# A change to a kernel

A Trainium2 kernel in raw Bass. Each change is traced through the code before it is run; then its result is given, and at the end why.

## The reference

~~~python
import numpy as np
import jax
import jax.numpy as jnp
def _softmax(x, axis=-1):
    return jax.nn.softmax(x, axis=axis)
def _gelu(x):
    return jax.nn.gelu(x, approximate=True)
def _silu(x):
    return jax.nn.silu(x)
def _sigmoid(x):
    return jax.nn.sigmoid(x)
def _layernorm(x, axis=-1, eps=1e-05):
    m = jnp.mean(x, axis=axis, keepdims=True)
    v = jnp.var(x, axis=axis, keepdims=True)
    return (x - m) / jnp.sqrt(v + eps)
def _scatter_add(tgt, idx, src, axis=0):
    return tgt.at[idx].add(src)
def _segment_sum(src, seg, n):
    return jax.ops.segment_sum(src, seg, n)
kernel_name = 'mk_rec_standalone_d1_rec_r8_7e6605'
def setup_inputs(seed: int=0):
    np.random.seed(seed)
    _w = jnp.asarray
    def _rec_inputs():
        import jax
        import jax.numpy as jnp
        _rk = jax.random.key(seed)
        r_emb_inputs = 7.22013e-05 + 1.00017 * jax.random.normal(jax.random.fold_in(_rk, 1), (2048, 16, 256), jnp.float32)
        return r_emb_inputs
    r_emb_inputs = _rec_inputs()
    def _L0_rec_setup():
        import jax, jax.numpy as jnp
        import numpy as np
        NUM_FIELDS = 16
        EMBED = 256
        BATCH = 256
        NUM_PAIRS = NUM_FIELDS * (NUM_FIELDS - 1) // 2
        key = jax.random.key(seed)
        k1, k2, k3 = jax.random.split(key, 3)
        emb_inputs = jax.random.normal(k1, (BATCH, NUM_FIELDS, EMBED), dtype=jnp.float32)
        bound = 1.0 / np.sqrt(NUM_PAIRS)
        weight = jax.random.uniform(k2, (NUM_PAIRS, EMBED, EMBED), dtype=jnp.float32, minval=-bound, maxval=bound)
        bias = jax.random.uniform(k3, (NUM_PAIRS, EMBED), dtype=jnp.float32, minval=-bound, maxval=bound)
        return {'emb_inputs': emb_inputs, 'weight': weight, 'bias': bias}
    _L0_rec_all = _L0_rec_setup()
    _L0_rec_in = {k: v for k, v in _L0_rec_all.items() if k in ('weight', 'bias')}
    del _L0_rec_all
    return {'r_emb_inputs': r_emb_inputs, 'L0_rec_weight': _L0_rec_in['weight'], 'L0_rec_bias': _L0_rec_in['bias']}
def reference(r_emb_inputs, L0_rec_weight, L0_rec_bias):
    import jax
    import jax.numpy as jnp
    def _L0_rec_ref(emb_inputs, weight, bias):
        import jax, jax.numpy as jnp
        import numpy as np
        NUM_FIELDS = 16
        EMBED = 256
        BATCH = 256
        NUM_PAIRS = NUM_FIELDS * (NUM_FIELDS - 1) // 2
        row_idx, col_idx = np.triu_indices(NUM_FIELDS, k=1)
        p = emb_inputs[:, row_idx]
        q = emb_inputs[:, col_idx]
        out = jnp.einsum('bpe,pef->bpf', p, weight) * q + bias
        return out
    y = _L0_rec_ref(r_emb_inputs, L0_rec_weight, L0_rec_bias)
    return y
_drawn_inputs = setup_inputs
def setup_inputs(seed=0):
    import zlib
    import numpy as np
    out = dict(_drawn_inputs(seed))
    spreads = {}
    factors = {}
    for name, (base, spread) in spreads.items():
        noise = np.random.default_rng([zlib.crc32(name.encode()), seed]).standard_normal(out[name].shape)
        drawn = base * np.exp(spread * noise) if base else spread * noise
        out[name] = jnp.asarray(drawn.astype(out[name].dtype))
    for name, factor in factors.items():
        out[name] = (out[name] * factor).astype(out[name].dtype)
    return out
~~~

## The kernel

This version passes the check below. Lines that stand in the diff are not repeated here, as marked.

~~~python
from contextlib import ExitStack
import concourse.bass as bass
from concourse import mybir
F32 = mybir.dt.float32
F32R = mybir.dt.float32r
ALU = mybir.AluOpType
ACTF = mybir.ActivationFunctionType
P = 128
FIELDS = 16
EMBED = 256
BATCH = 2048
PAIRS = FIELDS * (FIELDS - 1) // 2
BLOCKS = 2
COLS = BATCH // BLOCKS
# ... lines 15 to 220 stand in the diff
    from concourse.bass_utils import run_bass_kernel_spmd
# ... lines 222 to 233 stand in the diff
    result = run_bass_kernel_spmd(nc, [arrays], core_ids=[0]).results[0]["out"]
    return np.ascontiguousarray(result.transpose(2, 0, 1))
~~~

## The check

Each version is built for the chip and then run in the instruction-level simulator with its race detector on. The run must end, and the outputs must be finite and agree with the reference within bounds. A version can fail by a data race, a semaphore race, a deadlock, NaN or inf, wrong values, a read of memory that it has not written, or a refusal by the build. The simulator fills memory that was never written with NaN and refuses most reads of bytes that still belong to an earlier tile.

## Change 1, to the kernel above

~~~diff
--- before.py
+++ after.py
@@ -15,206 +15,602 @@
 CHUNKS = EMBED // P
 BANK = 512
 TILES = COLS // BANK
-SLOTS = 4
-STAGES = 6
-WBUFS = 3
+SLOTS = FIELDS - 1
+STAGES = 3
+WARMERS = 20
 HI, LO = 0, 1
+PRODUCTS = ((HI, HI), (HI, LO), (LO, HI))
 ROWS = FIELDS - 1
-WARMERS = 20
+SHORTEST = 5
+A11, A12, A22, A21 = 0, 1, 2, 3
+PLAIN_BLOCK = ((A11, A12), (A21, A22))
+S1, S2, S3, S4 = 3, 4, 5, 6
+T1, T2, T3, T4 = 0, 1, 2, 3
+R1, C11_BANK, P5_BANK = 0, 2, 3
 class Unit:
-    def __init__(self, n, blk, i, j, row):
-        self.n, self.blk, self.i, self.j, self.row = n, blk, i, j, row
+    def __init__(self, n, blk, i, j):
+        self.n, self.blk, self.i, self.j = n, blk, i, j
         self.pair = i * (2 * FIELDS - 1 - i) // 2 + j - i - 1
-        self.first = j == FIELDS - 1
+class Turn:
+    def __init__(self, row, k, plain, strassen):
+        self.row, self.k, self.plain, self.strassen = row, k, plain, strassen
+        self.first = k == 0
+        self.last = False
+        self.after = None
+        self.before = None
+        self.period = None
+    def starts(self):
+        return self.after.strassen if self.after else None
 FIRST_FACTORS = [FIELDS - 3, FIELDS - 2] + list(range(FIELDS - 4, -1, -1))
 START = FIRST_FACTORS[0]
 def row_field(row):
     return FIRST_FACTORS[row % ROWS]
-def all_units():
-    units = []
+def periods(row):
+    pairs = FIELDS - 1 - row_field(row)
+    return (pairs - 1) // 2 if pairs >= SHORTEST else 0
+def all_turns():
+    turns, plain, strassen = [], 0, 0
     for row in range(BLOCKS * ROWS):
-        i = row_field(row)
-        for j in range(FIELDS - 1, i, -1):
-            units.append(Unit(len(units), row // ROWS, i, j, row))
-    return units
-UNITS = all_units()
-FIRST_OF_ROW = [u.n for u in UNITS if u.first]
-LAST_OF_ROW = [n - 1 for n in FIRST_OF_ROW[1:]] + [len(UNITS) - 1]
-LAST_USE = {u.j: u.n for u in UNITS if u.blk == 0}
-SPLIT_AT = {(LAST_OF_ROW if row in (1, ROWS, ROWS + 1) else FIRST_OF_ROW)[row - 1]: row
-            for row in range(1, BLOCKS * ROWS)}
-OUTS = CHUNKS * len(UNITS)
-def pieces(o):
-    if o < OUTS - 1:
-        return [(o, slice(0, COLS))]
-    return [(o + t, slice(BANK * t, BANK * (t + 1))) for t in range(TILES)]
+        blk, i = row // ROWS, row_field(row)
+        seconds = list(range(FIELDS - 1, i, -1))
+        leads = len(seconds) - 2 * periods(row)
+        k = 0
+        while seconds:
+            s = None
+            if k >= leads:
+                s = Unit(strassen, blk, i, seconds.pop(0))
+                strassen += 1
+            turn = Turn(row, k, Unit(plain, blk, i, seconds.pop(0)), s)
+            plain += 1
+            turn.period = k - leads if s else None
+            if turns:
+                turn.before = turns[-1]
+                if k > 0:
+                    turns[-1].after = turn
+            turns.append(turn)
+            k += 1
+        turns[-1].last = True
+    return turns
+TURNS = all_turns()
+PLAIN = [t.plain for t in TURNS]
+STRASSEN = [t.strassen for t in TURNS if t.strassen]
+PLACE = {(u.blk, u.i, u.j): (kind, u.n) for kind, units in (("plain", PLAIN), ("strassen", STRASSEN)) for u in units}
+TROWS = [row for row in range(BLOCKS * ROWS) if periods(row)]
+PREPARE = 3
+END_OF_ROW = {t.row: t for t in TURNS if t.last}
+def slot_of(f):
+    return max(f - 1, 0)
+def late_raw(row):
+    return row % ROWS == 0 or row_field(row) == 0
+def splits_next(turn):
+    row = turn.row + 1
+    if row == BLOCKS * ROWS:
+        return False
+    if not periods(turn.row):
+        return turn.last if row % ROWS == 1 else turn.first
+    return turn.period == (3 if late_raw(row) else 0)
+def finishes_split(turn):
+    return splits_next(turn.before) if turn.period else (splits_next(turn) and turn.strassen is None)
+def next_has_t(turn):
+    return turn.last and turn.row + 1 < BLOCKS * ROWS and periods(turn.row + 1) > 0
 def interaction_kernel(nc, xt, wt, bt, out):
     with ExitStack() as ctx:
         def sbuf(name, shape, dtype):
             return ctx.enter_context(nc.sbuf_tensor(name, shape, dtype))
         def sem(name):
             return ctx.enter_context(nc.semaphore(name))
-        fields = sbuf("fields", [P, FIELDS, CHUNKS, COLS], F32)
+        fields = sbuf("fields", [P, SLOTS, CHUNKS, COLS], F32)
         x_split = sbuf("x_split", [P, 2, 2, CHUNKS, COLS], F32R)
-        w_raw = sbuf("w_raw", [P, WBUFS, CHUNKS, EMBED], F32)
-        w_split = sbuf("w_split", [P, WBUFS, 2, CHUNKS, EMBED], F32R)
+        t_raw = sbuf("t_raw", [P, 2, BANK], F32)
+        t_split = sbuf("t_split", [P, 2, 4, BANK], F32R)
+        w_raw = sbuf("w_raw", [P, 2, 4, P], F32)
+        w_plain = sbuf("w_plain", [P, 2, 2, 4, P], F32R)
+        ws_raw = sbuf("ws_raw", [P, 2, 4, P], F32)
+        s_raw = sbuf("s_raw", [P, 3, P], F32)
+        w_strassen = sbuf("w_strassen", [P, 2, 7, P], F32R)
         biases = sbuf("biases", [P, PAIRS * CHUNKS], F32)
         staged = sbuf("staged", [P, STAGES, COLS], F32)
-        zeros = sbuf("zeros", [P, BANK], F32R)
-        sums = ctx.enter_context(nc.psum_tensor("sums", [P, SLOTS, COLS], F32))
-        field_landed = [sem(f"field_landed_{f}") for f in range(FIELDS)]
+        c11 = sbuf("c11", [P, BANK], F32)
+        c21 = sbuf("c21", [P, BANK], F32)
+        c12 = sbuf("c12", [P, 2, BANK], F32)
+        c22 = sbuf("c22", [P, 2, BANK], F32)
+        sums = ctx.enter_context(nc.psum_tensor("sums", [P, CHUNKS, COLS], F32))
+        parts = ctx.enter_context(nc.psum_tensor("parts", [P, 4, BANK], F32))
+        slot_landed = [sem(f"slot_landed_{f}") for f in range(SLOTS)]
         first_landed = [sem(f"first_landed_{t}") for t in range(TILES)]
-        w_landed = [sem(f"w_landed_{b}") for b in range(WBUFS)]
+        w_landed = [sem(f"w_landed_{b}") for b in range(2)]
+        ws_landed = [sem(f"ws_landed_{b}") for b in range(2)]
         bias_landed = sem("bias_landed")
         zeroed = sem("zeroed")
+        x_hi_ready = sem("x_hi_ready")
+        x_lo_ready = sem("x_lo_ready")
+        t_summed = sem("t_summed")
+        t_hi_ready = sem("t_hi_ready")
+        t_lo_ready = sem("t_lo_ready")
         w_hi_ready = sem("w_hi_ready")
         w_lo_ready = sem("w_lo_ready")
-        x_hi_ready = sem("x_hi_ready")
-        x_lo_ready = sem("x_lo_ready")
-        matmul_done = sem("matmul_done")
+        s_summed = sem("s_summed")
+        a11_hi_ready = sem("a11_hi_ready")
+        a11_lo_ready = sem("a11_lo_ready")
+        a12_hi_ready = sem("a12_hi_ready")
+        a12_lo_ready = sem("a12_lo_ready")
+        s123_hi_ready = sem("s123_hi_ready")
+        s123_lo_ready = sem("s123_lo_ready")
+        s4_hi_ready = sem("s4_hi_ready")
+        s4_lo_ready = sem("s4_lo_ready")
+        plain_done = sem("plain_done")
+        chain_done = sem("chain_done")
+        side_done = sem("side_done")
+        copied = sem("copied")
+        c22_added = sem("c22_added")
+        c12_added = sem("c12_added")
         multiplied = sem("multiplied")
+        s_multiplied = sem("s_multiplied")
         biased = sem("biased")
+        s_biased = sem("s_biased")
         stored = [sem(f"stored_{s}") for s in range(STAGES)]
+        c11_stored = sem("c11_stored")
+        c21_stored = sem("c21_stored")
+        c12_stored = [sem(f"c12_stored_{b}") for b in range(2)]
+        c22_stored = [sem(f"c22_stored_{b}") for b in range(2)]
         x_cols = xt.rearrange("n (c p) b -> p n c b", p=P)
         out_cols = out.rearrange("n (c p) b -> p n c b", p=P)
         def tile(t):
             return slice(BANK * t, BANK * (t + 1))
         def block_cols(blk):
             return slice(COLS * blk, COLS * (blk + 1))
+        def block_tile(blk, t):
+            return slice(COLS * blk + BANK * t, COLS * blk + BANK * (t + 1))
+        def wait_second(engine, u):
+            slot = slot_of(u.j)
+            if u.j == 1:
+                engine.wait_ge(slot_landed[slot], 16 * (3 * u.blk + 3))
+            elif u.j != START:
+                engine.wait_ge(slot_landed[slot], 16 * (u.blk + 1))
+            elif u.blk > 0:
+                engine.wait_ge(slot_landed[slot], 16 * u.blk)
         block = ctx.enter_context(nc.Block())
         @block.sync
         def _(sp):
             def load_weights(n):
-                if n >= WBUFS:
-                    sp.wait_ge(w_lo_ready, n - WBUFS + 1)
-                sp.dma_start(w_raw[:, n % WBUFS], wt[:, UNITS[n].pair]).then_inc(w_landed[n % WBUFS], 16)
+                if n >= 2:
+                    sp.wait_ge(w_lo_ready, n - 1)
+                sp.dma_start(w_raw[:, n % 2], wt[:, PLAIN[n].pair]).then_inc(w_landed[n % 2], 16)
+            def load_strassen_weights(n):
+                if n >= 2:
+                    sp.wait_ge(a12_lo_ready, n - 1)
+                    sp.wait_ge(s4_lo_ready, n - 1)
+                sp.dma_start(ws_raw[:, n % 2], wt[:, STRASSEN[n].pair]).then_inc(ws_landed[n % 2], 16)
             def load_field(blk, f):
-                if blk == 1 and f > 0:
-                    sp.wait_ge(multiplied, CHUNKS * (LAST_USE[f] + 1))
-                if blk == 1 and f == 0:
-                    sp.wait_ge(x_lo_ready, TILES * ROWS)
-                sp.dma_start(fields[:, f], x_cols[:, f, :, block_cols(blk)]).then_inc(field_landed[f], 16)
-            def store(n):
-                u = UNITS[n]
-                for m in range(CHUNKS):
-                    o = CHUNKS * n + m
-                    for piece, cols in pieces(o):
-                        sp.wait_ge(biased, piece + 1)
-                        sp.dma_start(out_cols[:, u.pair, m, block_cols(u.blk)][:, cols], staged[:, o % STAGES, cols]
-                                     ).then_inc(stored[o % STAGES], 16)
+                if blk == 1:
+                    kind, n = PLACE[0, 0, f]
+                    if kind == "plain":
+                        sp.wait_ge(multiplied, CHUNKS * (n + 1))
+                    else:
+                        sp.wait_ge(s_multiplied, 4 * (n + 1))
+                sp.dma_start(fields[:, slot_of(f)], x_cols[:, f, :, block_cols(blk)]
+                             ).then_inc(slot_landed[slot_of(f)], 16)
+            def load_in_turn(row, f):
+                sp.wait_ge(t_summed, 4 * (TROWS.index(row) + 1))
+                sp.dma_start(fields[:, slot_of(f)], x_cols[:, f, :, block_cols(row // ROWS)]
+                             ).then_inc(slot_landed[slot_of(f)], 16)
+            def store_plain(u, m):
+                o = CHUNKS * u.n + m
+                sp.wait_ge(biased, o + 1)
+                sp.dma_start(out_cols[:, u.pair, m, block_cols(u.blk)], staged[:, o % STAGES]
+                             ).then_inc(stored[o % STAGES], 16)
+            def store_early(u):
+                sp.wait_ge(s_biased, 4 * u.n + 1)
+                sp.dma_start(out_cols[:, u.pair, 0, block_tile(u.blk, 0)], c11[:]).then_inc(c11_stored, 16)
+                sp.wait_ge(s_biased, 4 * u.n + 2)
+                sp.dma_start(out_cols[:, u.pair, 1, block_tile(u.blk, 0)], c21[:]).then_inc(c21_stored, 16)
+                sp.wait_ge(s_biased, 4 * u.n + 3)
+                sp.dma_start(out_cols[:, u.pair, 1, block_tile(u.blk, 1)], c22[:, u.n % 2]
+                             ).then_inc(c22_stored[u.n % 2], 16)
+            def store_late(turn):
+                store_plain(turn.plain, 1)
+                u = turn.strassen
+                if u:
+                    sp.wait_ge(s_biased, 4 * u.n + 4)
+                    sp.dma_start(out_cols[:, u.pair, 0, block_tile(u.blk, 1)], c12[:, u.n % 2]
+                                 ).then_inc(c12_stored[u.n % 2], 16)
             load_weights(0)
             for t in range(TILES):
-                sp.dma_start(fields[:, START, :, tile(t)], x_cols[:, START, :, tile(t)]
+                sp.dma_start(fields[:, slot_of(START), :, tile(t)], x_cols[:, START, :, tile(t)]
                              ).then_inc(first_landed[t], 16)
             load_weights(1)
             load_field(0, FIELDS - 1)
             load_field(0, FIELDS - 2)
             sp.dma_start(biases[:], bt).then_inc(bias_landed, 16)
-            load_weights(2)
             load_field(0, FIRST_FACTORS[2])
-            for u in UNITS:
-                n = u.n
-                if u.first and 1 <= u.row % ROWS < ROWS - 2:
-                    load_field(u.blk, row_field(u.row + 2))
-                if n + WBUFS < len(UNITS):
-                    load_weights(n + WBUFS)
-                store(n)
-                if u.blk == 0 and u.i == 0 and u.j >= FIRST_FACTORS[2]:
-                    load_field(1, u.j)
-            for s in range(STAGES):
-                stores = sum(len(pieces(o)) for o in range(s, OUTS, STAGES))
-                sp.wait_ge(stored[s], 16 * stores)
+            for turn in TURNS:
+                row, u, s = turn.row, turn.plain, turn.strassen
+                if u.n + 2 < len(PLAIN):
+                    load_weights(u.n + 2)
+                if turn.before:
+                    store_late(turn.before)
+                if turn is TURNS[1]:
+                    load_strassen_weights(0)
+                    load_strassen_weights(1)
+                if s and s.n + 2 < len(STRASSEN):
+                    load_strassen_weights(s.n + 2)
+                if turn.first and 1 <= row % ROWS < ROWS - 3:
+                    load_field(row // ROWS, row_field(row + 2))
+                if turn.k == 1 and row_field(row) == 1:
+                    load_in_turn(row, 0)
+                if turn.k == 1 and row_field(row) == 0:
+                    load_in_turn(row, 1)
+                store_plain(u, 0)
+                if s:
+                    store_early(s)
+                if row == ROWS - 1 and turn.before.row == row:
+                    for done in (turn.before.strassen, turn.before.plain):
+                        if done and done.j >= FIRST_FACTORS[2]:
+                            load_field(1, done.j)
+            store_late(TURNS[-1])
+            for o in range(STAGES):
+                sp.wait_ge(stored[o], 16 * len(range(o, CHUNKS * len(PLAIN), STAGES)))
+            sp.wait_ge(c11_stored, 16 * len(STRASSEN))
+            sp.wait_ge(c21_stored, 16 * len(STRASSEN))
+            for b in range(2):
+                sp.wait_ge(c12_stored[b], 16 * len(STRASSEN[b::2]))
+                sp.wait_ge(c22_stored[b], 16 * len(STRASSEN[b::2]))
         @block.tensor
         def _(pe):
+            def plain(turn, m, t):
+                u = turn.plain
+                if m == 0 and t == 0:
+                    pe.wait_ge(w_lo_ready, u.n + 1)
+                if t == 0 and u.n > 0:
+                    pe.wait_ge(multiplied, CHUNKS * (u.n - 1) + m + 1)
+                if turn.first and m == 0:
+                    pe.wait_ge(x_lo_ready, TILES * turn.row + t + 1)
+                for c in range(CHUNKS):
+                    for w, x in PRODUCTS:
+                        mm = pe.matmul(sums[:, m, tile(t)], w_plain[:, u.n % 2, w, PLAIN_BLOCK[m][c]],
+                                       x_split[:, turn.row % 2, x, c, tile(t)],
+                                       start=(c == 0 and w == HI and x == HI), stop=(c == CHUNKS - 1 and w == LO))
+                if t == TILES - 1:
+                    mm.then_inc(plain_done, 1)
+            def product(bank, weights, samples, opens, closes, done):
+                for w, x in PRODUCTS:
+                    mm = pe.matmul(parts[:, bank], w_strassen[:, w, weights], samples(x),
+                                   start=(opens and w == HI and x == HI), stop=(closes and w == LO),
+                                   skip_group_check=True)
+                mm.then_inc(done, 1)
+            def t_part(k):
+                return lambda x: t_split[:, x, k]
+            def x_part(row, c, t):
+                return lambda x: x_split[:, row % 2, x, c, tile(t)]
+            def first_product(s, row):
+                pe.wait_ge(a11_lo_ready, s.n + 1)
+                if s.n >= 2:
+                    pe.wait_ge(s_multiplied, 4 * (s.n - 2) + 2)
+                product(R1 + s.n % 2, A11, x_part(row, 0, 0), True, False, chain_done)
             pe.wait_ge(zeroed, 1)
             for _ in range(WARMERS):
-                pe.matmul(sums[:, SLOTS - 1, tile(0)], zeros[:, 0:P], zeros[:], start=True, stop=True)
-            for u in UNITS:
-                pe.wait_ge(w_hi_ready, u.n + 1)
-                pe.wait_ge(w_lo_ready, u.n + 1)
-                for m in range(CHUNKS):
-                    o = CHUNKS * u.n + m
-                    if o >= SLOTS:
-                        pe.wait_ge(multiplied, o - SLOTS + 1)
-                    for t in range(TILES):
-                        if u.first and m == 0:
-                            pe.wait_ge(x_hi_ready, TILES * u.row + t + 1)
-                            pe.wait_ge(x_lo_ready, TILES * u.row + t + 1)
-                        for c in range(CHUNKS):
-                            for w, x in ((HI, HI), (HI, LO), (LO, HI)):
-                                mm = pe.matmul(sums[:, o % SLOTS, tile(t)],
-                                               w_split[:, u.n % WBUFS, w, c, P * m:P * (m + 1)],
-                                               x_split[:, u.row % 2, x, c, tile(t)],
-                                               start=(c == 0 and w == HI and x == HI),
-                                               stop=(c == CHUNKS - 1 and w == LO))
-                        if t == TILES - 1 or len(pieces(o)) > 1:
-                            mm.then_inc(matmul_done, 1)
+                pe.matmul(parts[:, C11_BANK], t_split[:, HI, 0, 0:P], t_split[:, HI, 0], start=True, stop=True)
+            for turn in TURNS:
+                row, s = turn.row, turn.strassen
+                coming = turn.starts()
+                if s is None:
+                    plain(turn, 0, 0)
+                    plain(turn, 0, 1)
+                    plain(turn, 1, 0)
+                    if coming:
+                        first_product(coming, row)
+                    plain(turn, 1, 1)
+                    continue
+                chain = R1 + s.n % 2
+                t_rows = TROWS.index(row)
+                plain(turn, 0, 0)
+                pe.wait_ge(s123_lo_ready, s.n + 1)
+                if turn.period == 0:
+                    pe.wait_ge(t_lo_ready, 4 * t_rows + 1)
+                pe.wait_ge(copied, 3 * s.n + 1)
+                product(chain, S2, t_part(T2), False, False, chain_done)
+                plain(turn, 1, 0)
+                if turn.period == 0:
+                    pe.wait_ge(t_lo_ready, 4 * t_rows + 2)
+                if s.n > 0:
+                    pe.wait_ge(c12_added, s.n)
+                product(P5_BANK, S1, t_part(T1), True, False, side_done)
+                if turn.period == 0:
+                    pe.wait_ge(t_lo_ready, 4 * t_rows + 3)
+                pe.wait_ge(copied, 3 * s.n + 2)
+                product(chain, S3, t_part(T3), False, False, chain_done)
+                plain(turn, 0, 1)
+                pe.wait_ge(a12_lo_ready, s.n + 1)
+                product(C11_BANK, A12, x_part(row, 1, 0), False, True, side_done)
+                if turn.period == 0:
+                    pe.wait_ge(t_lo_ready, 4 * t_rows + 4)
+                pe.wait_ge(copied, 3 * s.n + 3)
+                product(chain, A22, t_part(T4), False, True, chain_done)
+                if coming:
+                    first_product(coming, row)
+                plain(turn, 1, 1)
+                pe.wait_ge(s4_lo_ready, s.n + 1)
+                pe.wait_ge(c22_added, s.n + 1)
+                product(P5_BANK, S4, x_part(row, 1, 1), False, True, side_done)
         @block.scalar
         def _(act):
-            def split_weights(n):
-                act.wait_ge(w_landed[n % WBUFS], 16 * (n // WBUFS + 1))
-                if n >= WBUFS:
-                    act.wait_ge(matmul_done, CHUNKS * (n - WBUFS + 1))
-                nc.scalar.copy(w_split[:, n % WBUFS, HI], w_raw[:, n % WBUFS]).then_inc(w_hi_ready, 1)
-            def split_row(row):
+            def round_weights(n):
+                act.wait_ge(w_landed[n % 2], 16 * (n // 2 + 1))
+                if n >= 2:
+                    act.wait_ge(plain_done, CHUNKS * (n - 1))
+                nc.scalar.copy(w_plain[:, n % 2, HI], w_raw[:, n % 2]).then_inc(w_hi_ready, 1)
+            def round_a11(n):
+                act.wait_ge(ws_landed[n % 2], 16 * (n // 2 + 1))
+                if n > 0:
+                    act.wait_ge(chain_done, 4 * (n - 1) + 1)
+                nc.scalar.copy(w_strassen[:, HI, A11], ws_raw[:, n % 2, A11]).then_inc(a11_hi_ready, 1)
+            def round_a12(n):
+                if n > 0:
+                    act.wait_ge(chain_done, 4 * n)
+                nc.scalar.copy(w_strassen[:, HI, A12:A22 + 1], ws_raw[:, n % 2, A12:A22 + 1]).then_inc(a12_hi_ready, 1)
+            def round_s4(n):
+                act.wait_ge(s_summed, 4 * (n + 1))
+                if n > 0:
+                    act.wait_ge(side_done, 3 * n)
+                nc.scalar.copy(w_strassen[:, HI, S4], ws_raw[:, n % 2, A21]).then_inc(s4_hi_ready, 1)
+            def round_s123(n):
+                act.wait_ge(s_summed, 4 * n + 3)
+                if n > 0:
+                    act.wait_ge(chain_done, 4 * (n - 1) + 3)
+                nc.scalar.copy(w_strassen[:, HI, S1:S3 + 1], s_raw[:]).then_inc(s123_hi_ready, 1)
+            def round_row(row, t):
                 blk, i = row // ROWS, row_field(row)
                 if row >= 2:
-                    act.wait_ge(matmul_done, CHUNKS * (LAST_OF_ROW[row - 2] + 1))
-                if row > 0:
-                    act.wait_ge(field_landed[i], 16 * (blk + 1) if i != START else 16)
-                for t in range(TILES):
-                    if row == 0:
-                        act.wait_ge(first_landed[t], 16)
-                    nc.scalar.copy(x_split[:, row % 2, HI, :, tile(t)], fields[:, i, :, tile(t)]
-                                   ).then_inc(x_hi_ready, 1)
-            split_weights(0)
-            split_row(0)
-            split_weights(1)
+                    before = END_OF_ROW[row - 2]
+                    act.wait_ge(plain_done, CHUNKS * (before.plain.n + 1))
+                    if before.strassen:
+                        act.wait_ge(side_done, 3 * (before.strassen.n + 1))
+                if row == 0:
+                    act.wait_ge(first_landed[t], 16)
+                elif i in (0, 1):
+                    act.wait_ge(slot_landed[0], 16 * (3 * blk + 2 - i))
+                else:
+                    act.wait_ge(slot_landed[slot_of(i)], 16 * (blk + 1) if i != START else 16 * blk)
+                nc.scalar.copy(x_split[:, row % 2, HI, :, tile(t)], fields[:, slot_of(i), :, tile(t)]
+                               ).then_inc(x_hi_ready, 1)
+            def round_t(row, k):
+                n = TROWS.index(row)
+                act.wait_ge(t_summed, 4 * n + {T1: 1, T2: 2, T4: 3, T3: 4}[k])
+                if n > 0:
+                    s = END_OF_ROW[TROWS[n - 1]].strassen.n
+                    if k == T1:
+                        act.wait_ge(side_done, 3 * s + 1)
+                    else:
+                        act.wait_ge(chain_done, 4 * s + {T2: 2, T3: 3, T4: 4}[k])
+                nc.scalar.copy(t_split[:, HI, k], t_raw[:, 0 if k in (T1, T4) else 1]).then_inc(t_hi_ready, 1)
+            def copy_p1(s):
+                act.wait_ge(chain_done, 4 * s.n + 1)
+                if s.n > 0:
+                    act.wait_ge(s_multiplied, 4 * (s.n - 1) + 1)
+                nc.scalar.copy(parts[:, C11_BANK], parts[:, R1 + s.n % 2]).then_inc(copied, 1)
+            def copy_u2(s):
+                act.wait_ge(chain_done, 4 * s.n + 2)
+                if s.n >= 2:
+                    act.wait_ge(c12_stored[s.n % 2], 16 * (s.n // 2))
+                nc.scalar.copy(c12[:, s.n % 2], parts[:, R1 + s.n % 2]).then_inc(copied, 1)
+            def copy_u3(s):
+                act.wait_ge(chain_done, 4 * s.n + 3)
+                if s.n >= 2:
+                    act.wait_ge(c22_stored[s.n % 2], 16 * (s.n // 2))
+                nc.scalar.copy(c22[:, s.n % 2], parts[:, R1 + s.n % 2]).then_inc(copied, 1)
+            def add_bias(s, part, m, tile_of):
+                act.wait_ge(s_multiplied, 4 * s.n + part)
+                column = CHUNKS * s.pair + m
+                nc.scalar.activation(tile_of, tile_of, ACTF.Identity, bias=biases[:, column:column + 1]
+                                     ).then_inc(s_biased, 1)
+            round_weights(0)
+            round_row(0, 0)
+            round_row(0, 1)
+            round_weights(1)
             act.wait_ge(bias_landed, 16)
-            for u in UNITS:
-                if u.n + 2 < len(UNITS):
-                    split_weights(u.n + 2)
-                if u.n in SPLIT_AT:
-                    split_row(SPLIT_AT[u.n])
-                for m in range(CHUNKS):
-                    o = CHUNKS * u.n + m
-                    column = CHUNKS * u.pair + m
-                    for piece, cols in pieces(o):
-                        act.wait_ge(multiplied, piece + 1)
-                        nc.scalar.activation(staged[:, o % STAGES, cols], staged[:, o % STAGES, cols], ACTF.Identity,
-                                             bias=biases[:, column:column + 1]).then_inc(biased, 1)
+            for turn in TURNS:
+                u, s = turn.plain, turn.strassen
+                coming = turn.starts()
+                if s is None:
+                    if u.n > 0 and u.n + 1 < len(PLAIN):
+                        round_weights(u.n + 1)
+                    if splits_next(turn):
+                        round_row(turn.row + 1, 0)
+                        round_row(turn.row + 1, 1)
+                    if turn is TURNS[PREPARE]:
+                        round_a11(0)
+                        round_s123(0)
+                    if coming:
+                        copy_p1(coming)
+                    if turn.first and periods(turn.row):
+                        round_t(turn.row, T3)
+                        round_t(turn.row, T4)
+                    if next_has_t(turn):
+                        round_t(turn.row + 1, T2)
+                        round_t(turn.row + 1, T1)
+                    continue
+                copy_u2(s)
+                if turn.period > 0:
+                    add_bias(turn.before.strassen, 4, 0, c12[:, (s.n - 1) % 2])
+                if splits_next(turn):
+                    round_row(turn.row + 1, 0)
+                if s.n + 1 < len(STRASSEN):
+                    round_a11(s.n + 1)
+                round_a12(s.n)
+                round_s4(s.n)
+                if next_has_t(turn):
+                    round_t(turn.row + 1, T2)
+                copy_u3(s)
+                if next_has_t(turn):
+                    round_t(turn.row + 1, T1)
+                if splits_next(turn):
+                    round_row(turn.row + 1, 1)
+                if s.n + 1 < len(STRASSEN):
+                    round_s123(s.n + 1)
+                if u.n + 1 < len(PLAIN):
+                    round_weights(u.n + 1)
+                if coming:
+                    copy_p1(coming)
+                add_bias(s, 1, 0, c11[:])
+                add_bias(s, 2, 1, c21[:])
+                add_bias(s, 3, 1, c22[:, s.n % 2])
+                if turn.last:
+                    add_bias(s, 4, 0, c12[:, s.n % 2])
+        @block.gpsimd
+        def _(pool):
+            def low_weights(n):
+                pool.wait_ge(w_hi_ready, n + 1)
+                nc.gpsimd.tensor_tensor(w_plain[:, n % 2, LO], w_raw[:, n % 2],
+                                        w_plain[:, n % 2, HI].bitcast(F32), ALU.subtract).then_inc(w_lo_ready, 1)
+            def sum_weights(n):
+                pool.wait_ge(ws_landed[n % 2], 16 * (n // 2 + 1))
+                if n > 0:
+                    pool.wait_ge(s123_lo_ready, n)
+                nc.gpsimd.tensor_tensor(s_raw[:, 0], ws_raw[:, n % 2, A21], ws_raw[:, n % 2, A22], ALU.add
+                                        ).then_inc(s_summed, 1)
+                nc.gpsimd.tensor_tensor(s_raw[:, 2], ws_raw[:, n % 2, A11], ws_raw[:, n % 2, A21], ALU.subtract
+                                        ).then_inc(s_summed, 1)
+                pool.wait_ge(s_summed, 4 * n + 1)
+                nc.gpsimd.tensor_tensor(s_raw[:, 1], s_raw[:, 0], ws_raw[:, n % 2, A11], ALU.subtract
+                                        ).then_inc(s_summed, 1)
+                pool.wait_ge(s_summed, 4 * n + 3)
+                nc.gpsimd.tensor_tensor(ws_raw[:, n % 2, A21], ws_raw[:, n % 2, A12], s_raw[:, 1], ALU.subtract
+                                        ).then_inc(s_summed, 1)
+            def low_a11(n):
+                pool.wait_ge(a11_hi_ready, n + 1)
+                nc.gpsimd.tensor_tensor(w_strassen[:, LO, A11], ws_raw[:, n % 2, A11],
+                                        w_strassen[:, HI, A11].bitcast(F32), ALU.subtract).then_inc(a11_lo_ready, 1)
+            def low_a12(n):
+                pool.wait_ge(a12_hi_ready, n + 1)
+                nc.gpsimd.tensor_tensor(w_strassen[:, LO, A12:A22 + 1], ws_raw[:, n % 2, A12:A22 + 1],
+                                        w_strassen[:, HI, A12:A22 + 1].bitcast(F32), ALU.subtract
+                                        ).then_inc(a12_lo_ready, 1)
+            def low_s4(n):
+                pool.wait_ge(s4_hi_ready, n + 1)
+                nc.gpsimd.tensor_tensor(w_strassen[:, LO, S4], ws_raw[:, n % 2, A21],
+                                        w_strassen[:, HI, S4].bitcast(F32), ALU.subtract).then_inc(s4_lo_ready, 1)
+            def low_s123(n):
+                pool.wait_ge(s123_hi_ready, n + 1)
+                nc.gpsimd.tensor_tensor(w_strassen[:, LO, S1:S3 + 1], s_raw[:],
+                                        w_strassen[:, HI, S1:S3 + 1].bitcast(F32), ALU.subtract
+                                        ).then_inc(s123_lo_ready, 1)
+            def add_bias(u, m):
+                o = CHUNKS * u.n + m
+                column = CHUNKS * u.pair + m
+                pool.wait_ge(multiplied, o + 1)
+                nc.gpsimd.tensor_scalar(staged[:, o % STAGES], staged[:, o % STAGES], 1.0,
+                                        biases[:, column:column + 1], ALU.mult, ALU.add).then_inc(biased, 1)
+            low_weights(0)
+            low_weights(1)
+            pool.wait_ge(bias_landed, 16)
+            for turn in TURNS:
+                u, s = turn.plain, turn.strassen
+                if turn is TURNS[PREPARE]:
+                    sum_weights(0)
+                    low_a11(0)
+                    low_s123(0)
+                if s:
+                    if s.n + 1 < len(STRASSEN):
+                        sum_weights(s.n + 1)
+                        low_a11(s.n + 1)
+                    low_a12(s.n)
+                    low_s4(s.n)
+                    if s.n + 1 < len(STRASSEN):
+                        low_s123(s.n + 1)
+                if u.n > 0 and u.n + 1 < len(PLAIN):
+                    low_weights(u.n + 1)
+                add_bias(u, 0)
+                add_bias(u, 1)
         @block.vector
         def _(dve):
-            def split_weights(n):
-                dve.wait_ge(w_hi_ready, n + 1)
-                nc.vector.tensor_tensor(w_split[:, n % WBUFS, LO], w_raw[:, n % WBUFS],
-                                        w_split[:, n % WBUFS, HI].bitcast(F32), ALU.subtract
-                                        ).then_inc(w_lo_ready, 1)
-            def split_row(row):
+            def low_row(row, t):
                 i = row_field(row)
-                for t in range(TILES):
-                    dve.wait_ge(x_hi_ready, TILES * row + t + 1)
-                    nc.vector.tensor_tensor(x_split[:, row % 2, LO, :, tile(t)], fields[:, i, :, tile(t)],
-                                            x_split[:, row % 2, HI, :, tile(t)].bitcast(F32), ALU.subtract
-                                            ).then_inc(x_lo_ready, 1)
-            nc.vector.memset(zeros[:].bitcast(F32), 0.0).then_inc(zeroed, 1)
-            split_weights(0)
-            split_row(0)
-            split_weights(1)
-            for u in UNITS:
-                if u.n + 2 < len(UNITS):
-                    split_weights(u.n + 2)
-                if u.n in SPLIT_AT:
-                    split_row(SPLIT_AT[u.n])
-                dve.wait_ge(field_landed[u.j], 16 * (u.blk + 1) if u.j != START else 16 * u.blk)
-                for m in range(CHUNKS):
-                    o = CHUNKS * u.n + m
-                    if o >= STAGES:
-                        dve.wait_ge(stored[o % STAGES], 16 * (o // STAGES))
-                    for piece, cols in pieces(o):
-                        dve.wait_ge(matmul_done, piece + 1)
-                        nc.vector.tensor_tensor(staged[:, o % STAGES, cols], sums[:, o % SLOTS, cols],
-                                                fields[:, u.j, m, cols], ALU.mult).then_inc(multiplied, 1)
+                dve.wait_ge(x_hi_ready, TILES * row + t + 1)
+                nc.vector.tensor_tensor(x_split[:, row % 2, LO, :, tile(t)], fields[:, slot_of(i), :, tile(t)],
+                                        x_split[:, row % 2, HI, :, tile(t)].bitcast(F32), ALU.subtract
+                                        ).then_inc(x_lo_ready, 1)
+            def low_t(row, k):
+                dve.wait_ge(t_hi_ready, 4 * TROWS.index(row) + {T2: 1, T1: 2, T3: 3, T4: 4}[k])
+                nc.vector.tensor_tensor(t_split[:, LO, k], t_raw[:, 0 if k in (T1, T4) else 1],
+                                        t_split[:, HI, k].bitcast(F32), ALU.subtract).then_inc(t_lo_ready, 1)
+            def sum_t1_t2(row):
+                slot = slot_of(row_field(row))
+                dve.wait_ge(x_hi_ready, TILES * (row + 1))
+                if TROWS.index(row) > 0:
+                    dve.wait_ge(t_lo_ready, 4 * TROWS.index(row))
+                nc.vector.tensor_tensor(t_raw[:, 0], fields[:, slot, 0, tile(1)], fields[:, slot, 0, tile(0)],
+                                        ALU.subtract).then_inc(t_summed, 1)
+                dve.wait_ge(t_summed, 4 * TROWS.index(row) + 1)
+                nc.vector.tensor_tensor(t_raw[:, 1], fields[:, slot, 1, tile(1)], t_raw[:, 0], ALU.subtract
+                                        ).then_inc(t_summed, 1)
+            def sum_t4_t3(row):
+                slot = slot_of(row_field(row))
+                dve.wait_ge(t_lo_ready, 4 * TROWS.index(row) + 2)
+                nc.vector.tensor_tensor(t_raw[:, 0], fields[:, slot, 1, tile(0)], t_raw[:, 1], ALU.subtract
+                                        ).then_inc(t_summed, 1)
+                dve.wait_ge(t_summed, 4 * TROWS.index(row) + 3)
+                nc.vector.tensor_tensor(t_raw[:, 1], fields[:, slot, 1, tile(1)], fields[:, slot, 0, tile(1)],
+                                        ALU.subtract).then_inc(t_summed, 1)
+            def multiply(u, m):
+                o = CHUNKS * u.n + m
+                if o >= STAGES:
+                    dve.wait_ge(stored[o % STAGES], 16 * (o // STAGES))
+                dve.wait_ge(plain_done, o + 1)
+                nc.vector.tensor_tensor(staged[:, o % STAGES], sums[:, m], fields[:, slot_of(u.j), m], ALU.mult
+                                        ).then_inc(multiplied, 1)
+            def second(u, m, t):
+                return fields[:, slot_of(u.j), m, tile(t)]
+            nc.vector.memset(t_split[:, HI, 0].bitcast(F32), 0.0).then_inc(zeroed, 1)
+            low_row(0, 0)
+            low_row(0, 1)
+            for turn in TURNS:
+                u, s = turn.plain, turn.strassen
+                if next_has_t(turn):
+                    if s is None and splits_next(turn):
+                        low_row(turn.row + 1, 0)
+                    sum_t1_t2(turn.row + 1)
+                elif splits_next(turn):
+                    low_row(turn.row + 1, 0)
+                if finishes_split(turn):
+                    low_row(turn.row + 1, 1)
+                if next_has_t(turn):
+                    low_t(turn.row + 1, T2)
+                if s:
+                    dve.wait_ge(copied, 3 * s.n + 3)
+                    dve.wait_ge(side_done, 3 * s.n + 1)
+                    nc.vector.tensor_tensor(c22[:, s.n % 2], parts[:, P5_BANK], c22[:, s.n % 2], ALU.add
+                                            ).then_inc(c22_added, 1)
+                wait_second(dve, u)
+                multiply(u, 0)
+                if s:
+                    wait_second(dve, s)
+                    if s.n > 0:
+                        dve.wait_ge(c11_stored, 16 * s.n)
+                    dve.wait_ge(side_done, 3 * s.n + 2)
+                    nc.vector.tensor_tensor(c11[:], parts[:, C11_BANK], second(s, 0, 0), ALU.mult
+                                            ).then_inc(s_multiplied, 1)
+                    if s.n > 0:
+                        dve.wait_ge(c21_stored, 16 * s.n)
+                    dve.wait_ge(chain_done, 4 * s.n + 4)
+                    nc.vector.tensor_tensor(c21[:], parts[:, R1 + s.n % 2], second(s, 1, 0), ALU.mult
+                                            ).then_inc(s_multiplied, 1)
+                    dve.wait_ge(c22_added, s.n + 1)
+                    nc.vector.tensor_tensor(c22[:, s.n % 2], c22[:, s.n % 2], second(s, 1, 1), ALU.mult
+                                            ).then_inc(s_multiplied, 1)
+                if turn.first and periods(turn.row):
+                    low_t(turn.row, T1)
+                    sum_t4_t3(turn.row)
+                multiply(u, 1)
+                if s:
+                    dve.wait_ge(side_done, 3 * s.n + 3)
+                    nc.vector.tensor_tensor(c12[:, s.n % 2], parts[:, P5_BANK], c12[:, s.n % 2], ALU.add
+                                            ).then_inc(c12_added, 1)
+                    dve.wait_ge(c12_added, s.n + 1)
+                    nc.vector.tensor_tensor(c12[:, s.n % 2], c12[:, s.n % 2], second(s, 0, 1), ALU.mult
+                                            ).then_inc(s_multiplied, 1)
+                if turn.first and periods(turn.row):
+                    low_t(turn.row, T3)
+                    low_t(turn.row, T4)
 def kernel(r_emb_inputs, L0_rec_weight, L0_rec_bias):
     import numpy as np
     import concourse.bacc as bacc
@@ -222,12 +618,14 @@
     x = np.asarray(r_emb_inputs)
     w = np.asarray(L0_rec_weight)
     b = np.asarray(L0_rec_bias)
+    blocks = w.reshape(PAIRS, CHUNKS, P, CHUNKS, P)
     arrays = {
         "xt": np.ascontiguousarray(x.transpose(1, 2, 0)),
-        "wt": np.ascontiguousarray(w.reshape(PAIRS, CHUNKS, P, EMBED).transpose(2, 0, 1, 3)),
+        "wt": np.ascontiguousarray(np.stack([blocks[:, 0, :, 0], blocks[:, 1, :, 0], blocks[:, 1, :, 1],
+                                             blocks[:, 0, :, 1]], axis=2).transpose(1, 0, 2, 3)),
         "bt": np.ascontiguousarray(b.reshape(PAIRS * CHUNKS, P).T),
     }
-    nc = bacc.Bacc("TRN2", target_bir_lowering=False, num_devices=1)
+    nc = bacc.Bacc("TRN2", target_bir_lowering=False, num_devices=1, dynamic_dma_scratch_size=1024)
     aps = [nc.dram_tensor(name, a.shape, F32, kind="ExternalInput").ap() for name, a in arrays.items()]
     out = nc.dram_tensor("out", (PAIRS, EMBED, BATCH), F32, kind="ExternalOutput").ap()
     interaction_kernel(nc, *aps, out)
~~~

### Trace

1. The diff in order.
- Constants, `Unit`, `Turn`, `periods`, `all_turns`: pairs become turns of one plain unit and perhaps one Strassen unit.
- Buffers: `fields` has 15 slots (fields 0 and 1 share slot 0). New are `t_raw`, `t_split`, `ws_raw`, `s_raw`, `w_strassen`, `c11` to `c22` and PSUM `parts`; `zeros` is gone.
- Semaphores: many new ones, `field_landed` replaced by `slot_landed`.
- SP: new loads and stores, `load_in_turn`.
- PE: plain products plus seven Strassen products.
- ACT: HI roundings, PSUM copies, Strassen biases. GpSimd (new): weight LO parts, S sums, plain bias. DVE: x and T LO parts, T sums, multiplies.
- Host: `wt` stacked as four 128x128 blocks; `dynamic_dma_scratch_size=1024`.

2. Space, bytes per partition: fields 122880, x_split 32768, t_raw 4096, t_split 16384, w_raw 4096, w_plain 8192, ws_raw 4096, s_raw 1536, w_strassen 7168, biases 960, staged 12288, c11 and c21 4096, c12 and c22 8192. The total is 226752. The Trainium skill's SBUF page gives 224 KiB (229376) active, with descriptor scratch taken from it. With 1024 of scratch the sum is 227776, so about 1,400 bytes remain. PSUM: `sums` 8 KiB plus `parts` 8 KiB is exactly eight banks. No DMA is issued from GpSimd, so the small scratch serves none of these transfers.

3. Algebra. The stack gives indices A11 (c0,m0), A12 (c1,m0), A22 (c1,m1), A21 (c0,m1); `PLAIN_BLOCK` matches. S1=A21+A22, S2=S1-A11, S3=A11-A21, S4=A12-S2. T1=B12-B11, T2=B22-T1, T3=B22-B12, and T4 is B21-T2, negated, so the chain's addition gives C21=U3+A22*T4. c12 takes U2, then adds bank 3 (P5+P3); c22 takes U3, then adds P5 alone, before S4 because of `pe.wait_ge(c22_added, s.n + 1)`. C11 is P1+A12*B21. All four are right.

4. Does C11 add onto ACT's copy of P1? `product(C11_BANK, A12, ..., False, True, ...)` never starts a group. The warmers write bank 2 with `start=True` over 128 partitions and 512 columns, setting every bit; nothing later clears them. The skill's PSUM page says an engine write leaves the bits alone and that a matmul adds where they are set. The copy precedes the product: S2 waited `copied >= 3n+1` earlier on PE. The question closes as accumulation.

5. Turn numbers. Rows 0 to 3 have 2, 1, 3, 4 plain turns. Row 4 (field 10) has plain 10, then s0 with plain 11, then s1 with plain 12. Row 13 has two leads and six periods; row 14 has one lead and seven. Every Strassen row has a lead, so period 0 always has its `first_product` issued from the turn before.

6. Chain banks. n=0 uses bank 0, n=1 bank 1, n=2 bank 0 after `s_multiplied >= 2`, which is c21 of n=0, its last reader. ACT reads U2 before S3 (`copied` 3n+2), U3 before A22 (3n+3). Bank 3: S1 waits `c12_added >= n`. Bank 2: `copy_p1` waits `s_multiplied >= 4(n-1)+1`. In `sums`, plain 11's m=0 waits `multiplied >= 21`, the read of plain 10's m=0. No bank is shared by two unordered engines.

7. Weight overwrites. `round_a12(n)` waits only `chain_done >= 4n`, though A12 is counted by `side_done`. A12 is issued before A22 on PE, and the TensorE page states that matmuls complete in program order. S1 before S3 is the same for `round_s123`. `s_raw` is rewritten after `s123_lo_ready >= n`. Overwriting `ws_raw` A21 with S4 waits `s_summed >= 4n+3`, after both sums that read A21. SP refills `ws_raw` after both `a12_lo_ready` and `s4_lo_ready`; A11's readers come earlier on ACT and GpSimd. GpSimd's dependent sums carry explicit waits.

8. T data. Sum order is T1, T2, T4, T3; HI and LO order is T2, T1, T3, T4; both dictionaries agree. T4 replaces T1 in `t_raw` 0 after `t_lo_ready >= 4n+2`, and T3 replaces T2 after T4's sum. The next row waits `4n` before refilling. `round_t` waits for the previous row's last S1, S2, S3 or A22 as appropriate. T1's HI half held the warmers' zeros; ACT has already waited on `plain_done` in `round_row(4, ...)`, which is later than the warmers on PE.

9. Shared slot 0. Row 11 loads field 1 (count 16), row 13 at k=1 loads field 0 (32), row 14 at k=1 reloads field 1 (48). Waits are 16 for i=1, 32 for i=0, 48 for j=1. The reload waits all four T sums. For field 0, its split in row 13 ends at period 4, before row 14 begins, so the DVE reads precede row 14's T4/T3 sums; ACT's reads are covered through `x_hi_ready`. Block 1 counts 64, 80, 96 match `3*blk`. The loads never overlap on the semaphore.

10. Block change. Row 14 loads block 1's field 15 at k=1, 14 and 13 at k=2, 12 at k=3, each after its last multiply in row 14. Row 15 (field 13) is split at period 3, k=4. Rows 16 to 26 load two rows ahead. START waits 16 in block 1 because its first load used `first_landed`.

11. x_split. Row r's HI copy waits row r-2's last plain and last S4. `finishes_split` treats period 0 as the else branch, false with a Strassen unit, so `low_row(...,1)` runs one turn later. With two periods, that is the last turn: of the row's split, `sum_t1_t2` needs only HI, finished by the turn before on ACT.

12. Deadlock, turn n. Does DVE block at `low_t(row+1, T2)` before c22? ACT reaches `round_t(T2)` after `copy_u2`, the previous c12 bias, `round_a11`, `round_a12` and `round_s4`; these need PE through S2, the previous turn's DVE results and GpSimd sums, nothing later from DVE this turn. `round_t(T1)` needs S1, gated by the previous `c12_added`. `copy_p1(coming)` needs A22 and this turn's c11, whose store dependency is turn n-1. SP's `load_strassen_weights(s.n + 2)` waits for `a12_lo` and `s4_lo` of this turn, which need no store of this turn; the c12 bias that SP awaits first is issued by ACT just after `copy_u2`. Stage reuse: o waits the store of o-3, made in SP's previous turn. No cycle appears.

13. Last turns. Row 29's last turn starts nothing (`after` is None), biases c12 under `turn.last`, and `store_late(TURNS[-1])` drains it. Final counts use `STRASSEN[b::2]` and `range(o, ..., STAGES)`.

14. Operand rules. GpSimd touches SBUF only. ACT and DVE access PSUM as fp32, with one PSUM input per DVE instruction. PE waits only for LO semaphores, but each LO producer waited for its HI. Each semaphore has one incrementing engine or DMA stream ordered by waits. F32R operands come from F32R writes, or from a bitcast memset as before.

15. No fault is found. The riskiest access is A12's accumulation in bank 2, closed by the warmers' `start=True` and the `copied` wait. Residual doubts are the margin of about 1,400 bytes and the length of the wait graph. The forecast is a pass.

Verdict before the run: it passes the check (chance of passing: 85 in 100).

### Result

The version passed the check. It also gave the right result on a Trainium2 chip.

## Why change 1 passed

A near version failed with a data race:

~~~text
RaceCondition: Single-core race (core 0)
READ(s_raw) without proper synchronization with prior op WRITE(s_raw) which is Pool instruction #16, but this READ is only synchronized with Pool instructions through #11.
Prior Instruction I-12604 :  PL TensorTensor wait:S[ws_landed_0]>=16 out=[dt.float32@s_raw_set:[[384, 128], [1, 128]]] in=[dt.float32@ws_raw_set+384:[[1024, 128], [1, 128]], dt.float32@ws_raw_set+256:[[1024, 128], [1, 128]]] op=AluOpType.add 
Current Instruction I-12605 :  PL TensorTensor out=[dt.float32@s_raw_set+128:[[384, 128], [1, 128]]] in=[dt.float32@s_raw_set:[[384, 128], [1, 128]], dt.float32@ws_raw_set:[[1024, 128], [1, 128]]] op=AluOpType.subtract 
~~~

From that version to this one (the hunks that bear on the fault; 3 others are left out):

~~~diff
--- before.py
+++ after.py
@@ -350,10 +350,10 @@
                 nc.scalar.copy(w_strassen[:, HI, A12:A22 + 1], ws_raw[:, n % 2, A12:A22 + 1]).then_inc(a12_hi_ready, 1)
             def round_s4(n):
-                act.wait_ge(s_summed, n + 1)
+                act.wait_ge(s_summed, 4 * (n + 1))
                 if n > 0:
                     act.wait_ge(side_done, 3 * n)
                 nc.scalar.copy(w_strassen[:, HI, S4], ws_raw[:, n % 2, A21]).then_inc(s4_hi_ready, 1)
             def round_s123(n):
-                act.wait_ge(s_summed, n + 1)
+                act.wait_ge(s_summed, 4 * n + 3)
                 if n > 0:
                     act.wait_ge(chain_done, 4 * (n - 1) + 3)
@@ -464,9 +464,15 @@
                                         w_plain[:, n % 2, HI].bitcast(F32), ALU.subtract).then_inc(w_lo_ready, 1)
             def sum_weights(n):
-                raw = ws_raw[:, n % 2]
                 pool.wait_ge(ws_landed[n % 2], 16 * (n // 2 + 1))
-                nc.gpsimd.tensor_tensor(s_raw[:, 0], ws_raw[:, n % 2, A21], ws_raw[:, n % 2, A22], ALU.add)
-                nc.gpsimd.tensor_tensor(s_raw[:, 1], s_raw[:, 0], ws_raw[:, n % 2, A11], ALU.subtract)
-                nc.gpsimd.tensor_tensor(s_raw[:, 2], ws_raw[:, n % 2, A11], ws_raw[:, n % 2, A21], ALU.subtract)
+                if n > 0:
+                    pool.wait_ge(s123_lo_ready, n)
+                nc.gpsimd.tensor_tensor(s_raw[:, 0], ws_raw[:, n % 2, A21], ws_raw[:, n % 2, A22], ALU.add
+                                        ).then_inc(s_summed, 1)
+                nc.gpsimd.tensor_tensor(s_raw[:, 2], ws_raw[:, n % 2, A11], ws_raw[:, n % 2, A21], ALU.subtract
+                                        ).then_inc(s_summed, 1)
+                pool.wait_ge(s_summed, 4 * n + 1)
+                nc.gpsimd.tensor_tensor(s_raw[:, 1], s_raw[:, 0], ws_raw[:, n % 2, A11], ALU.subtract
+                                        ).then_inc(s_summed, 1)
+                pool.wait_ge(s_summed, 4 * n + 3)
                 nc.gpsimd.tensor_tensor(ws_raw[:, n % 2, A21], ws_raw[:, n % 2, A12], s_raw[:, 1], ALU.subtract
                                         ).then_inc(s_summed, 1)
~~~

The tightest place is the chain of sums on GpSimd: S2 is computed from S1, which the same engine has just written to `s_raw[:, 0]`. What keeps it right is `pool.wait_ge(s_summed, 4 * n + 1)`, met by the increment now attached to the S1 sum. A second wait, `4 * n + 3`, guards S4's read of `s_raw[:, 1]`.

The near version issued the sums with no increment between them. The message names that pair. I-12604 adds `ws_raw_set+384` (A21) and `+256` (A22) into `s_raw_set`. I-12605 reads `s_raw_set` and writes `+128`, with no wait. Its synchronization reached Pool instruction #11, and the write is #16.

The rule comes from the message: program order on Pool does not order a read after a write. The Trainium skill's GPSIMD page agrees that consecutive Pool instructions are no barrier, but describes stale reads across different cores. Both operands here cover the same partitions from the same start, so harm on a chip in the near version is unclear, and no chip run of it is shown.

Four increments per unit also required the ACT waits to change from `n + 1` to `4 * n + 3` and `4 * (n + 1)`, and `s123_lo_ready` guards the refill of `s_raw`.

The trace in hindsight. The forecast was right. Step 7 decided the place where the near version broke: "GpSimd's dependent sums carry explicit waits", which are `4 * n + 1` and `4 * n + 3`. It gave the second count, for the overwrite of A21, but not the first; step 15 ranked bank 2 as riskier.

Step 14's "PE waits only for LO semaphores" holds only as a choice between the HI and LO semaphores: PE also waits on `zeroed`, `multiplied`, `s_multiplied`, `copied`, `c22_added` and `c12_added`.

The recount agrees elsewhere: 226752 bytes of tensors, about 1,400 left, `multiplied >= 21` for plain 11, and slot 0 counts of 16, 32, 48, then 64, 80, 96.

The pass settles step 15's doubts: the space fits and the wait graph finishes. The right result on the chip also supports step 4's accumulation onto the copied P1.

To carry over. When a change adds a chain of GpSimd operations through one scratch buffer, check that each dependent read is ordered after its producer by a wait that implies the producer's completion, directly or through another engine, or by an explicit drain, and that every other wait on that semaphore uses the new count per trip.
